# A change to a kernel

A Trainium2 kernel in raw Bass. Each change is traced through the code before it is run; then its result is given, and at the end why.

## The inputs

From the reference program:

~~~python
kernel_name = 'mk_perceiver_d1_seqx_r4_9c2898'
~~~

The reference program's inputs, by name, type and shape:

~~~text
x: float32 [16, 64, 1024]
ctx_4096: float32 [16, 1024, 1024]
L0_xattn_x1_scale: float32 [1]
L0_xattn_x1_zp: float32 [1]
L0_xattn_x2_scale: float32 [1]
L0_xattn_x2_zp: float32 [1]
L0_attn_Wqkv: float32 [1024, 1088]
L0_attn_Wo: float32 [1024, 1024]
L0_ffn_weight: float32 [1024, 1024]
L0_ffn_bias: float32 [1024]
L0_ffn_gate_w: float32 [8, 1024]
L0_ffn_in_channel_scale: float32 [8, 1024]
L0_ffn_out_channel_scale: float32 [8, 1024]
~~~

## The kernel

This version passes the check below. Parts that the changes do not touch are left out, as marked.

~~~python
from contextlib import ExitStack
import numpy as np
import concourse.bass as bass
from concourse import mybir
F32 = mybir.dt.float32
F16 = mybir.dt.float16
BF16 = mybir.dt.bfloat16
U8 = mybir.dt.uint8
FP8 = mybir.dt.float8e4
I16 = mybir.dt.int16
I32 = mybir.dt.int32
ALU = mybir.AluOpType
ACT = mybir.ActivationFunctionType
AX = mybir.AxisListType
P = 128
B, S, H = 16, 64, 1024
TILES = B * S // P
NH, D = 32, 32
NQKV = NH * D + 2 * D
KT = H // P
E = 8
HALF = 512
# ... lines 23 to 25 left out
C_W, C_LN, C_ATT, C_XS = 256.0, 1024.0, 16.0, 16.0
ITEMS = 8
RING = 4
# ... lines 29 to 32 left out
UNITS = 66
# ... lines 34 to 44 left out
class Step:
# ... lines 46 to 49 left out
    def is_step(self, *steps):
        return self.i in steps
    def use(self, name):
        return TURNS[name, self.i - (name not in ("T10", "T11", "Tk")) + 2 * (name == "T0")]
    def bank(self, name):
        return self.use(name) % 2
    def turn(self, name):
        return self.use(name) // 2
# ... lines 58 to 65 stand in the diff
            uses += of(i - 1, "PT00 PT01 PT10 PT11 Ta0 Ta1")
        uses += of(i, "T10 T11") if i < TILES else []
        uses += of(i - 1, "T20 T21")
        uses += of(i, "Tk") if i < TILES else []
        uses += of(i - 1, "rl rT is0 is1")
    return {use: n for n, use in enumerate(uses)}
TURNS = turns()
class Chain:
    def __init__(self, e, sem):
        self.e, self.sem, self.n = e, sem, 0
    def link(self, ins):
        ins.then_inc(self.sem, 1)
        self.n += 1
        self.e.wait_ge(self.sem, self.n)
# ... lines 80 to 84 left out
def at_least(e, sem, value):
    if value > 0:
        e.wait_ge(sem, value)
def build(nc, x, context, wqkv, wo, w_t, bias, quant_in, small_in, scales_in, alibi, out):
    ctx = ExitStack()
    with ctx:
        def sb(name, shape, dt):
            return ctx.enter_context(nc.sbuf_tensor(name, shape, dt))
        def sem(name):
            return ctx.enter_context(nc.semaphore(name))
        Wqkv = [sb(f"Wqkv_{p}", [P, KT, NQKV], F16) for p in ("hi", "lo")]
        Wo_hl = sb("Wo", [P, 2, KT, H], F16)
        Wo = [Wo_hl[:, p] for p in range(2)]
# ... lines 98 to 105 left out
        sign_sb, lower_sb, pair_sb = small_sb[0:4 * E, 0:1], small_sb[0:4 * E, 1:2], small_sb[:, 2:4]
        scales = sb("scales", [4 * E, 2, H], F16)
# ... lines 108 to 123 left out
        X = [sb(f"X{k}", [P, H], F32) for k in range(XBUFS)]
        XL = sb("XL", [P, H], F32)
        a16 = sb("a16", [P, H], F16)
        aq = a16[:, :].bitcast(I16)
        aT = sb("aT", [P, KT, P], F16)
        T16 = [sb(f"T16_{p}", [P, KT, P], F16) for p in ("hi", "lo")]
        XS = [sb(f"XS_{p}", [P, KT, P], F16) for p in ("hi", "lo")]
        ln2T = sb("ln2T", [P, KT, P], F32)
        attT = [sb(f"attT_{p}", [P, KT, P], F16) for p in ("hi", "lo")]
        k_sb = sb("k_sb", [P, P], F32)
        qT = [sb(f"qT_{p}", [P, 2, KT, S], F16) for p in ("hi", "lo")]
        kbd = [sb(f"kbd_{p}", [P, 2, 2 * S], F16) for p in ("hi", "lo")]
        vbd = [sb(f"vbd_{p}", [P, 2, UNITS], F16) for p in ("hi", "lo")]
        Pr = sb("Pr", [P, 2, NH // 2 * S], F32)
        PT = [sb(f"PT_{p}", [P, 2, HALF], F16) for p in ("hi", "lo")]
        tok = sb("tok", [P, H], F32)
        st = [sb(f"st{k}", [P, 2, 6], F32) for k in range(3)]
        small = sb("small", [P, 21], F32)
        mv = [small[:, 2 * k:2 * k + 2] for k in range(3)]
        rstd = [small[:, 6 + 2 * k:8 + 2 * k] for k in range(3)]
        rowsum = small[:, 15:17]
        rs = small[:, 17:21]
        mx = sb("mx", [P, 2, 16], F32)
        rcp = sb("rcp", [P, 4, 2], F32)
        rt = sb("rt", [P, 4 * E], F32)
        rstack = sb("rstack", [P, 4, E], F16)
        rT = sb("rT", [4 * E, P], F16)
        C = ctx.enter_context(nc.psum_tensor("C", [P, 2, HALF], F32))
        T = ctx.enter_context(nc.psum_tensor("T", [P, 2, HALF], F32))
        R = ctx.enter_context(nc.psum_tensor("R", [P, 4, HALF], F32))
        s_quant = sem("s_quant")
        s_const = sem("s_const")
# ... lines 156 to 159 left out
        s_rf = [sem(f"s_rf{k}") for k in range(RING)]
        s_lw = [sem(f"s_lw{k}") for k in range(KT)]
        s_x = [sem(f"s_x{k}") for k in range(2)]
        s_scales = sem("s_scales")
        s_out = sem("s_out")
        s_init = sem("s_init")
        s_prep = sem("s_prep")
        s_whi = sem("s_whi")
# ... lines 168 to 182 left out
        s_qT = sem("s_qT")
        s_k = sem("s_k")
        s_vhi = sem("s_vhi")
        s_v = sem("s_v")
        s_Tk = sem("s_Tk")
        s_khi = sem("s_khi")
        s_qhi = sem("s_qhi")
        s_qlo = sem("s_qlo")
        s_sc = sem("s_sc")
# ... lines 192 to 197 left out
        s_pv = sem("s_pv")
        s_an = sem("s_an")
        s_Ta = sem("s_Ta")
# ... lines 201 to 229 left out
        def uses(t, c):
# ... lines 231 to 233 left out
        def weight_piece(k):
            return ring[:, k, :].rearrange("p (k n) -> p k n", k=2)
        def subtract_max(e, t, h, b):
            rows = Pr[:, b, h * HALF:(h + 1) * HALF].rearrange("p (g k) -> p g k", k=S)
            e.wait_ge(s_mx, t * 4 + 2 * h + b + 1)
            e.tensor_tensor(rows, rows, mx[:, b, 8 * h:8 * h + 8].unsqueeze(2).broadcast_to([P, 8, S]),
                            ALU.subtract).then_inc(s_sub[b], 1)
        def ln1_out(s):
            return tok if s.is_step(2) else XL
        def attT_half(part, h):
# ... lines 244 to 250 stand in the diff
            def load_piece(slot, use, dst, src):
                at_least(e, s_rf[slot], use)
                e.dma_start(dst, src).then_inc(s_ld[slot], 16)
            def load_context(t, first, count):
                for c in range(first, first + count):
                    pair, b = divmod(c, 2)
                    src = ctx_v[t * 2 + b:t * 2 + b + 1, :, 2 * pair:2 * pair + 2, :]
                    load_piece(c % RING, uses(t, c),
# ... lines 259 to 265 left out
            def first_half(s):
# ... lines 267 to 278 left out
                if s.is_step(0):
                    for k in range(KT):
                        e.dma_start(wqkv_raw[k], wqkv_v[:, k, :]).then_inc(s_lw[k], 16)
                    e.dma_start(small_sb[:, :], small_in).then_inc(s_const, 16)
                    for k in range(2):
                        e.dma_start(scales_raw[k], scales_in[:, k, :]).then_inc(s_scales, 16)
                if s.is_step(1):
# ... lines 286 to 289 left out
                    e.dma_start(bias_sb[:, :], bias.rearrange("(o n) -> o n", o=1)
                                .broadcast_to([P, H])).then_inc(s_bias, 16)
            run_steps(first_half, lambda s: None)
            e.wait_ge(s_out, 16 * TILES)
        dq = 1.0 / (C_W * C_LN)
        @block.gpsimd
        def _(e):
            chain = Chain(e, s_pool)
            link = chain.link
            e.memset(rs[:, 3:4], 0.0).then_inc(s_warm, 1)
            e.memset(bfill[:, BRING * H // 2:], BASE_PAIR).then_inc(s_fill, 1)
            for m in (ident, ident_h):
                link(e.memset(m[:, :], 0.0))
                link(e.affine_select(out=m[:, :], in_=m[:, :], compare_op=ALU.not_equal,
                                     fill=1.0, base=0, pattern=[[-1, P]], channel_multiplier=1))
            for m in vbd:
                link(e.memset(m[:, :, :], 0.0))
            for h in range(2):
                link(e.memset(vbd[0][h * S:(h + 1) * S, :, 2 * D + h:2 * D + h + 1], 1.0))
            for k, value in enumerate((-0.5, EPS)):
                link(e.memset(consts[:, k:k + 1], value))
            e.nop().then_inc(s_init, 1)
            def inv_std(k, t):
                e.wait_ge(s_st[k], t + 1)
                link(e.tensor_tensor(rstd[k][:, 0:1], mv[k][:, 1:2], consts[:, 1:2], ALU.add))
                e.tensor_tensor(rstd[k][:, 1:2], rstd[k][:, 0:1], consts[:, 0:1], ALU.pow)\
                    .then_inc(s_rstd[k], 1)
            def with_row_sum(t):
                e.wait_ge(s_row, t + 1)
# ... lines 319 to 336 stand in the diff
                e.wait_ge(s_xl2, m + 1)
                x_m = X[m % XBUFS]
                e.tensor_tensor(x_m[:, :], x_m[:, :], bias_sb[:, :], ALU.add).then_inc(s_x2b, 1)
            def total(t, n):
                cols, x_t = slice(n * HALF, (n + 1) * HALF), X[t % XBUFS]
                e.wait_ge(s_fe, t * 2 + n + 1)
# ... lines 343 to 353 stand in the diff
                inv_std(0, 1)
                with_row_sum(1)
            def step_1():
# ... lines 357 to 370 stand in the diff
                total(0, 1)
            def first_half(s):
                if s.is_step(1):
# ... lines 374 to 379 left out
                total(s.i - 2, 0)
                total(s.i - 2, 1)
            def second_half(s):
# ... lines 383 to 390 stand in the diff
                    inv_std(1, s.i)
                if s.next:
                    inv_std(0, s.i + 1)
                if s.middle:
                    if not s.is_step(2):
                        inv_std(2, s.i - 1)
                    with_bias(s.i - 1)
                if s.next:
                    with_row_sum(s.i + 1)
            run_steps(first_half, second_half)
        @block.scalar
        def _(e):
            def hi_part(dst, src, scale, done):
                e.activation(dst, src, ACT.Identity, scale=scale).then_inc(done, 1)
            def load_x(t):
                if t < XBUFS:
                    e.wait_ge(s_prep, 3)
# ... lines 408 to 410 left out
            def conv(t, c):
                slot, use = c % RING, uses(t, c)
                e.wait_ge(s_ld[slot], (use + 1) * 16)
                before = (t - 1) * 4 + 4 if c < 2 else (t - 1) * 4 + c // 2 + 1
                at_least(e, s_ctx, before if c < BRING else t * 4 + 1)
                e.activation(b8[:, c % BRING, :], ring[:, slot, :], ACT.Identity, scale=qR2,
                             bias=qZ2).then_inc(s_rf[slot], 1)
            def wqkv_hi(first, count):
                for k in range(first, first + count):
                    e.wait_ge(s_lw[k], 16)
                    e.activation(Wqkv[0][:, k, :], wqkv_raw[k], ACT.Identity, scale=C_W).then_inc(s_whi, 1)
            def wo_hi(k):
                e.wait_ge(s_ld[k], (weight_uses("wo") + 1) * 16)
                if k == 0:
                    e.wait_ge(s_wlo, KT)
                e.activation(Wo[0][:, 2 * k:2 * k + 2, :], weight_piece(k), ACT.Identity, scale=C_W)\
                    .then_inc(s_whi, 1)
            def sign(k):
                e.wait_ge(s_ld[k], (weight_uses("ffn") + 1) * 16)
                e.activation(sgn[:, 2 * k:2 * k + 2, :], weight_piece(k), ACT.Sign, scale=1.0,
                             saturate=False).then_inc(s_rf[k], 1)
# ... lines 432 to 452 left out
            def ta_hi(s, h):
                m = s.i - 1
                e.wait_ge(s_Ta, m * 2 + h + 1)
# ... lines 456 to 459 left out
            def t1_hi(s, c):
                e.wait_ge(s_T1, s.i * 2 + c + 1)
                if c == 0:
                    at_least(e, s_qT, s.i * 2)
                hi_part(T16[0][:, 4 * c:4 * c + 4, :].rearrange("p k t -> p (k t)"),
                        T[:, s.bank(f"T1{c}"), :], C_LN, s_t1hi)
            def k_copy(s):
                e.wait_ge(s_kv, s.i + 1)
                at_least(e, s_Tk, s.i)
                e.activation(k_sb[:, :].rearrange("p (r d) -> p r d", r=4),
                             C[:, 0, 0:D].unsqueeze(1).broadcast_to([P, 4, D]), ACT.Identity,
                             scale=dq).then_inc(s_k, 1)
            def v_copy(s):
                e.wait_ge(s_kv, s.i + 1)
                at_least(e, s_pv, s.i * 4)
                for b in range(2):
                    for h in range(2):
                        last = e.activation(vbd[0][h * S:(h + 1) * S, b, h * D:(h + 1) * D],
                                            C[b * S:(b + 1) * S, 0, D:2 * D], ACT.Identity, scale=dq)
                last.then_inc(s_vhi, 1)
            def t2_copy(s, c):
                m = s.i - 1
                e.wait_ge(s_T2, m * 2 + c + 1)
# ... lines 483 to 493 stand in the diff
                    e.wait_ge(s_const, 16)
                at_least(e, s_sc, s.i * 2)
                for j in range(2):
                    last = e.activation(kbd[0][:, :, j * S:(j + 1) * S],
                                        T[:, s.bank("Tk"), 0:P].rearrange("p (b k) -> p b k", b=2),
                                        ACT.Identity, scale=pair_sb[:, j:j + 1])
                last.then_inc(s_khi, 1)
            def t0_copy(s):
                bank = s.bank("T0")
# ... lines 503 to 506 left out
            def router_exp(s):
                m = s.i - 1
                e.wait_ge(s_nmx, m + 1)
                e.activation(rt[:, E:2 * E], rt[:, 0:E], ACT.Exp, bias=rs[:, 0:1]).then_inc(s_rexp, 1)
# ... lines 511 to 526 left out
            e.wait_ge(s_prep, 1)
# ... lines 528 to 536 left out
            def step_0(s):
# ... lines 538 to 547 left out
                k_copy(s)
                q_hi(s, 0)
                q_hi(s, 1)
                k_hi(s)
                v_copy(s)
                conv(1, 4)
                conv(1, 5)
            def step_1(s, ahead):
                exp(s, 0, 0)
# ... lines 557 to 593 stand in the diff
                ta_hi(ahead, 0)
                t2_copy(s, 0)
                t2_copy(s, 1)
                conv(2, 2)
# ... lines 598 to 600 left out
                conv(2, 3)
# ... lines 602 to 680 left out
        def _(e):
            chain = Chain(e, s_dve)
            link = chain.link
            def lo_part(dst, src, hi, scale, done):
                if scale == 1.0:
                    e.tensor_tensor(dst, src, hi, ALU.subtract).then_inc(done, 1)
                else:
                    e.scalar_tensor_tensor(dst, src, scale, hi, ALU.mult, ALU.subtract)\
                        .then_inc(done, 1)
            e.memset(bfill[:, 0:BRING * H // 2], BASE_PAIR).then_inc(s_fill, 1)
# ... lines 691 to 693 left out
            e.tensor_tensor(qS12, qS1, qS2, ALU.mult).then_inc(s_prep, 1)
            e.wait_ge(s_prep, 1)
# ... lines 696 to 704 left out
            link(e.tensor_copy(zfrac[:, 1, :], qT1.broadcast_to([P, S])))
            link(e.tensor_tensor(qT2, qT1, zfrac[:, 1, 0:1], ALU.subtract))
            e.tensor_copy(zfrac[:, 2, :], qT2.broadcast_to([P, S])).then_inc(s_prep, 1)
            e.wait_ge(s_prep, 2)
            def wqkv_lo(first, count):
                for k in range(first, first + count):
                    e.wait_ge(s_whi, k + 1)
                    lo_part(Wqkv[1][:, k, :], wqkv_raw[k], Wqkv[0][:, k, :], C_W, s_wlo)
            def wo_lo(k):
# ... lines 714 to 719 stand in the diff
                for h in halves:
                    half_stats(k, src, h)
                e.sem_inc(s_step, 1)
                e.bn_aggr(mv[k][:, :], st[k][:, :, :].rearrange("p a s -> p (a s)")).then_inc(s_st[k], 1)
            def norm(k, t, dst, src, ins_done):
                e.wait_ge(s_rstd[k], t + 1)
                ins = e.tensor_scalar(dst[:, :], src[:, :], mv[k][:, 0:1], rstd[k][:, 1:2],
                                      ALU.subtract, ALU.mult)
# ... lines 728 to 734 stand in the diff
                link(e.tensor_scalar(tok[:, :], x_in(t)[:, :], mv[0][:, 0:1], rstd[0][:, 1:2],
                                     ALU.subtract, ALU.mult))
                between()
                at_least(e, s_T0, min(t, 2))
                at_least(e, s_aT, 16 * (t - 2))
                link(e.tensor_scalar(aq, tok[:, :], qR1, qZ1, ALU.mult, ALU.add))
                link(e.tensor_scalar(aq, aq, 0.0, 255.0, ALU.max, ALU.min))
                at_least(e, s_xc, t)
                e.tensor_scalar(a16[:, :], aq, qZi, None, ALU.subtract, ALU.add,
                                accum_out=rowsum[:, 0:1]).then_inc(s_a, 1)
                e.wait_ge(s_a, t + 1)
                e.tensor_scalar(rowsum[:, 1:2], rowsum[:, 0:1], qKf, qC, ALU.add, ALU.mult)\
                    .then_inc(s_row, 1)
# ... lines 748 to 752 left out
            def x1(s):
                src = X[s.i % XBUFS]
                e.wait_ge(s_ctx, s.i * 4 + 4)
                e.wait_ge(s_xc, s.i + 1)
                e.scalar_tensor_tensor(src[:, :], C[:, :, :].rearrange("p a n -> p (a n)"), qS12,
                                       src[:, :], ALU.mult, ALU.add).then_inc(s_x1, 1)
                e.wait_ge(s_x1, s.i + 1)
                stats(1, src)
            def norm1(s):
                if s.is_step(2):
                    e.wait_ge(s_Ta, 4)
                elif s.back:
                    e.wait_ge(s_y, (s.i - 1) * 2)
                norm(1, s.i, ln1_out(s), X[s.i % XBUFS], lambda ins: ins.then_inc(s_xl1, 1))
            def t1_lo(s, c):
                bank = s.bank(f"T1{c}")
                e.wait_ge(s_t1hi, s.i * 2 + c + 1)
                sl = slice(4 * c, 4 * c + 4)
                lo_part(T16[1][:, sl, :].rearrange("p k t -> p (k t)"), T[:, bank, :],
                        T16[0][:, sl, :].rearrange("p k t -> p (k t)"), C_LN, s_free[bank])
            def v_lo(s):
                e.wait_ge(s_vhi, s.i + 1)
                for b in range(2):
                    for h in range(2):
                        at = (slice(h * S, (h + 1) * S), b, slice(h * D, (h + 1) * D))
                        last = e.scalar_tensor_tensor(vbd[1][at], C[b * S:(b + 1) * S, 0, D:2 * D],
                                                      1.0 / (C_W * C_LN), vbd[0][at],
# ... lines 780 to 788 stand in the diff
                for j in range(2):
                    at = (slice(None), slice(None), slice(j * S, (j + 1) * S))
                    last = e.scalar_tensor_tensor(kbd[1][at], T[:, bank, 0:P]
                                                  .rearrange("p (b k) -> p b k", b=2),
                                                  pair_sb[:, j:j + 1], kbd[0][at],
                                                  ALU.mult, ALU.subtract)
                last.then_inc(s_free[bank], 1)
            def scores_in(t, h, b):
                e.wait_ge(s_sc, t * 2 + b + 1)
# ... lines 798 to 801 left out
                e.scalar_tensor_tensor(Pr[:, b, cols], R[:, 2 * b + h, :], SCALE, alibi_sb[:, cols],
                                       ALU.mult, ALU.add).then_inc(s_stt, 1)
            def row_max(t, h, b):
                e.wait_ge(s_stt, t * 4 + 2 * h + b + 1)
                e.tensor_reduce(mx[:, b, 8 * h:8 * h + 8], Pr[:, b, h * HALF:(h + 1) * HALF]
                                .rearrange("p (g k) -> p g k", k=S), AX.X, ALU.max).then_inc(s_mx, 1)
            def pt_lo(s, h, b):
                bank = s.bank(f"PT{h}{b}")
                e.wait_ge(s_pthi, (s.i - 1) * 4 + 2 * h + b + 1)
                lo_part(PT[1][:, b, :], T[:, bank, :], PT[0][:, b, :], 1.0, s_free[bank])
            def attn_rows(s, h, b):
                n = (s.i - 1) * 4 + 2 * h + b
                e.wait_ge(s_pv, n + 1)
                at_least(e, s_an, n)
                u = R[:, 2 * b + h, 0:4 * UNITS].rearrange("p (u w) -> p u w", w=UNITS)
                link(e.reciprocal(rcp[:, :, :], u[:, :, 2 * D:UNITS]))
                o = tok[:, (2 * b + h) * 256:(2 * b + h + 1) * 256]
                e.tensor_tensor(o.rearrange("p (u h d) -> p u h d", u=4, h=2),
                                u[:, :, 0:2 * D].rearrange("p u (h d) -> p u h d", h=2),
                                rcp[:, :, :].unsqueeze(3).broadcast_to([P, 4, 2, D]),
                                ALU.mult).then_inc(s_an, 1)
            def ta_lo(s, h):
                bank = s.bank(f"Ta{h}")
                e.wait_ge(s_tahi, (s.i - 1) * 2 + h + 1)
                for b in range(2):
                    last = e.scalar_tensor_tensor(
                        attT_half(1, h)[:, b, :, :],
                        T[:, bank, b * 256:(b + 1) * 256].rearrange("p (g t) -> p g t", t=S),
                        C_ATT, attT_half(0, h)[:, b, :, :], ALU.mult, ALU.subtract)
                last.then_inc(s_free[bank], 1)
            def x2(s, n):
# ... lines 833 to 836 left out
                e.scalar_tensor_tensor(x_m[:, cols], project_to(m, n), 1.0 / (C_W * C_ATT), x_m[:, cols],
                                       ALU.mult, ALU.add).then_inc(s_x2, 1)
# ... lines 839 to 852 left out
            def router_max(s):
                m, bank = s.i - 1, s.bank("rl")
                e.wait_ge(s_rl, m + 1)
                e.tensor_copy(rt[:, 0:E], T[:, bank, 0:E]).then_inc(s_free[bank], 1)
                e.wait_ge(s_free[bank], s.turn("rl") + 1)
                e.tensor_reduce(rs[:, 0:1], rt[:, 0:E], AX.X, ALU.max, negate=True).then_inc(s_nmx, 1)
# ... lines 859 to 879 left out
            def result(s, n):
# ... lines 881 to 884 left out
                e.scalar_tensor_tensor(XL[:, cols], R[:, 2 + n, :], 1.0 / C_XS, XL[:, cols],
                                       ALU.mult, ALU.mult).then_inc(s_fe, 1)
# ... lines 887 to 925 left out
            def step_0(s):
                x1(s)
                norm1(s)
# ... lines 929 to 932 left out
                q_lo(s, 0)
                q_lo(s, 1)
                k_lo(s)
                v_lo(s)
# ... lines 937 to 964 stand in the diff
                pt_lo(ahead, 0, 0)
                pt_lo(ahead, 0, 1)
                x2(s, 1)
                attn_rows(ahead, 0, 0)
                norm2(s)
                attn_rows(ahead, 0, 1)
                pt_lo(ahead, 1, 0)
                pt_lo(ahead, 1, 1)
# ... lines 973 to 978 stand in the diff
                xs(s, 0)
                xs(s, 1)
                xs_lo(s, 0)
                xs_lo(s, 1)
                x2(ahead, 0)
                x1(ahead)
                x2(ahead, 1)
                norm1(ahead)
# ... lines 987 to 1048 left out
        def _(e):
            e.wait_ge(s_init, 1)
            e.wait_ge(s_prep, 2)
            uneven = e.alloc_register("uneven")
            e.reg_load(uneven, zflag[0:1, 0:1])
            low, high = range(KT // 2), range(KT // 2, KT)
            def k_low(ks):
                return ks[0] == 0
# ... lines 1057 to 1062 left out
            def split_product(dst, lhs, rhs, first, last):
                e.matmul(dst, lhs[0], rhs[0], start=first, stop=False)
                e.matmul(dst, lhs[0], rhs[1], start=False, stop=False)
                return e.matmul(dst, lhs[1], rhs[0], start=False, stop=last)
            def t0(s):
                bank = bank_for(s, "T0")
                e.wait_ge(s_a, s.i + 2)
                for k in range(KT):
                    at = slice(k * P, (k + 1) * P)
                    last = e.transpose(T[:, bank, :].bitcast(F16)[:, at], a16[:, at], ident_h[:, :])
                last.then_inc(s_T0, 1)
            def context(t, pair, s=None):
# ... lines 1075 to 1084 left out
                e.wait_ge(s_rf[c % RING], uses(t, c) + 1)
# ... lines 1086 to 1100 left out
            def transposes(s, name, blocks, done):
                bank = bank_for(s, name)
                for n, src in enumerate(blocks):
                    last = e.transpose(T[:, bank, n * P:(n + 1) * P], src, ident[:, :])
                last.then_inc(done, 1)
            def t1(s):
                e.wait_ge(s_xl1, s.i + 1)
                for c in range(2):
                    transposes(s, f"T1{c}", [ln1_out(s)[:, k * P:(k + 1) * P]
                                             for k in range(4 * c, 4 * c + 4)], s_T1)
            def kv(s, ks=range(KT)):
                if k_low(ks):
                    emptied(s, "T10")
                    emptied(s, "T11")
                    e.wait_ge(s_x1, s.i + 1)
                for k in ks:
                    if s.is_step(0):
                        e.wait_ge(s_wlo, k + 1)
                    last = split_product(C[:, 0, 0:2 * D], [t[:, k, :] for t in T16],
                                         [w[:, k, H:NQKV] for w in Wqkv], k == 0, k == KT - 1)
                if ks[-1] == KT - 1:
# ... lines 1122 to 1134 stand in the diff
                                 skip_group_check=True)
                        e.matmul(dst, hi, rows[1], start=False, stop=False, skip_group_check=True)
                        last = e.matmul(dst, lo, rows[0], start=False, stop=k == KT - 1,
                                        skip_group_check=True)
                if ks[-1] == KT - 1:
                    last.then_inc(s_qT, 1)
            def tk(s):
                e.wait_ge(s_k, s.i + 1)
                transposes(s, "Tk", [k_sb[:, :]], s_Tk)
            def scores(s, b):
# ... lines 1145 to 1150 stand in the diff
                    for x, y in ((0, 0), (0, 1), (1, 0)):
                        for r in range(2):
                            rows = slice(64 * r, 64 * r + 64)
                            lhs = qT[x][rows, b, 2 * pair:2 * pair + 2, :].rearrange("p g t -> p (g t)")
                            last = e.matmul(R[:, 2 * b + r, pair * P:(pair + 1) * P], lhs,
                                            kbd[y][rows, b, :], start=x + y == 0, stop=x == 1)
                last.then_inc(s_sc, 1)
            def pt(s, h, b):
# ... lines 1159 to 1162 left out
                at = 4 * h * P
                transposes(s, f"PT{h}{b}", [Pr[:, b, at + n * P:at + (n + 1) * P] for n in range(4)],
                           s_PT)
            def pv(s, h, b):
                m = s.i - 1
                emptied(s, f"PT{h}{b}")
                if h == 0 and b == 0:
                    e.wait_ge(s_v, m + 1)
                    if m > 1:
                        e.wait_ge(s_ose, m)
                    else:
                        e.wait_ge(s_stt, m * 4 + 4)
                if b == 1 and m > 1:
                    e.wait_ge(s_fe, (m - 1) * 2 + h + 1)
                for n in range(4):
                    dst = R[:, 2 * b + h, n * UNITS:(n + 1) * UNITS]
                    lhs = [p[:, b, n * P:(n + 1) * P] for p in PT]
                    last = split_product(dst, lhs, [v[:, b, :] for v in vbd], True, True)
                last.then_inc(s_pv, 1)
            def ta(s, h):
                e.wait_ge(s_an, (s.i - 1) * 4 + 2 * h + 2)
                transposes(s, f"Ta{h}", [tok[:, b * HALF + n * P:b * HALF + (n + 1) * P]
                                         for b in range(2) for n in (2 * h, 2 * h + 1)], s_Ta)
# ... lines 1186 to 1194 stand in the diff
                    emptied(s, "Ta1")
                for k in ks:
                    if s.is_step(1) and n == 0:
                        e.wait_ge(s_rf[k // 2], weight_uses("wo") + 1)
                    last = split_product(project_to(s.i - 1, n), [t[:, k, :] for t in attT],
                                         [w[:, k, n * HALF:(n + 1) * HALF] for w in Wo],
                                         k == 0, k == KT - 1)
                if k == KT - 1:
                    last.then_inc(s_wo, 1)
# ... lines 1204 to 1209 left out
            def router(s):
# ... lines 1211 to 1213 left out
                for k in range(KT):
                    last = e.matmul(T[:, bank, 0:E], ln2T[:, k, :], gate_sb[:, k, :],
                                    start=k == 0, stop=k == KT - 1)
                last.then_inc(s_rl, 1)
# ... lines 1218 to 1223 left out
            def inscale(s, c):
                bank = bank_for(s, f"is{c}")
                if c == 0:
                    emptied(s, "rT")
                    if s.is_step(1):
                        e.wait_ge(s_prep, 3)
                for k in range(4):
                    at = (4 * c + k) * P
                    last = e.matmul(T[:, bank, k * P:(k + 1) * P], insc[:, at:at + P], rT[:, :],
                                    start=True, stop=True)
                last.then_inc(s_is, 1)
            def outscale(s, n):
                emptied(Step(s.i - 1), f"is{n}")
                if s.is_step(2):
                    e.wait_ge(s_x2, 3 + n)
                    e.wait_ge(s_an, 8)
# ... lines 1240 to 1247 left out
            def ffn(s, n, ks):
                for k in ks:
                    for part in range(2):
                        last = e.matmul(R[:, 2 + n, :], XS[part][:, k, :],
                                        sgn[:, k, n * HALF:(n + 1) * HALF],
                                        start=k == 0 and part == 0, stop=k == KT - 1 and part == 1)
                if k == KT - 1:
                    last.then_inc(s_ffn, 1)
# ... lines 1256 to 1259 left out
            def step_0(s):
# ... lines 1261 to 1264 left out
                for k in range(KT):
                    kv(s, [k])
                    query(s, 0, [k])
                    query(s, 1, [k])
                tk(s)
                scores(s, 0)
                scores(s, 1)
                context(1, 0, s)
                context(1, 1)
            def step_1(s, ahead):
                context(1, 2)
# ... lines 1276 to 1294 stand in the diff
                project(s, 1, low)
                project(s, 0, high)
                pt(ahead, 0, 0)
                pt(ahead, 0, 1)
# ... lines 1299 to 1305 stand in the diff
                t2(s)
# ... lines 1307 to 1321 stand in the diff
                ffn(ahead, 0, low)
                outscale(ahead, 1)
                ffn(ahead, 0, high)
                t1(ahead)
                ffn(ahead, 1, low)
                ffn(ahead, 1, high)
# ... lines 1328 to 1414 left out
def kernel(**inputs):
# ... lines 1416 to 1423 left out
    scales = [np.asarray(inputs[n]) for n in ("L0_ffn_in_channel_scale", "L0_ffn_out_channel_scale")]
# ... lines 1425 to 1434 left out
~~~

## The check

Each version is built for the chip and then run in the instruction-level simulator with its race detector on. The run must end, and the outputs must be finite and agree with the reference within bounds. A version can fail by a data race, a semaphore race, a deadlock, NaN or inf, wrong values, a read of memory that it has not written, or a refusal by the build. The simulator fills memory that was never written with NaN and refuses most reads of bytes that still belong to an earlier tile.

## Change 1, to the kernel above

~~~diff
--- before.py
+++ after.py
@@ -58,8 +58,9 @@
 def turns():
     def of(t, names):
         return [(n, t) for n in names.split()]
-    uses = of(0, "T0") + of(1, "T0") + of(0, "T10 T11 Tk PT00 PT01 PT10 PT11 Ta0")
-    uses += of(1, "T10 T11") + of(0, "Ta1") + of(1, "Tk PT00 PT01 PT10 PT11 Ta0")
+    uses = of(0, "T0") + of(1, "T0") + of(0, "T10 T11 Tk PT00 PT01")
+    uses += of(1, "T10 T11") + of(0, "PT10 PT11 Ta0") + of(1, "Tk") + of(0, "Ta1")
+    uses += of(1, "PT00 PT01 PT10 PT11 Ta0")
     uses += of(0, "T20 T21 rl") + of(1, "Ta1") + of(0, "rT is0 is1")
     for i in range(2, TILES + 1):
         if i > 2:
@@ -244,7 +245,11 @@
             return attT[part][:, 4 * h:4 * h + 4, :].rearrange("p g (b t) -> p b g t", b=2)
         scales_raw = [X[2 + k][0:4 * E, :] for k in range(2)]
         def project_to(m, n):
-            return C[:, n, :] if m == 0 else R[:, n, :]
+            return C[:, 1 - n, :] if m == 0 else R[:, n, :]
+        def query_to(i, n):
+            return C[:, n, :] if i == 1 else R[:, 2 + n, :]
+        def queries_at(i, n):
+            return 2 * i + 1 + (1 - n if i == 1 else n)
         block = ctx.enter_context(nc.Block())
         @block.sync
         def _(e):
@@ -319,18 +324,6 @@
                 x_t = X[t % XBUFS]
                 e.tensor_tensor(x_t[:, :], x_t[:, :], rowsum[:, 1:2].broadcast_to([P, H]), ALU.add)\
                     .then_inc(s_xc, 1)
-            def scales_by_part():
-                e.wait_ge(s_const, 16)
-                e.wait_ge(s_scales, 32)
-                for k in range(2):
-                    part, raw = scales[:, k, :], scales_raw[k]
-                    link(e.tensor_copy(part, raw))
-                    link(e.tensor_tensor(part, part, sign_sb.broadcast_to([4 * E, H]), ALU.mult))
-                    link(e.tensor_tensor(raw, raw, lower_sb.broadcast_to([4 * E, H]), ALU.mult))
-                    last = e.tensor_tensor(part, part, raw, ALU.add)
-                    if k == 0:
-                        link(last)
-                last.then_inc(s_prep, 1)
             def with_bias(m):
                 if m == 0:
                     e.wait_ge(s_bias, 16)
@@ -343,11 +336,6 @@
                 if n == 0:
                     e.wait_ge(s_x2b, t + 1)
                 e.tensor_tensor(x_t[:, cols], x_t[:, cols], XL[:, cols], ALU.add).then_inc(s_y, 1)
-            def wo_lo(k):
-                e.wait_ge(s_whi, KT + k + 1)
-                hi, lo = (w[:, 2 * k:2 * k + 2, :] for w in Wo)
-                link(e.tensor_scalar(weight_piece(k), weight_piece(k), C_W, None, ALU.mult))
-                e.tensor_tensor(lo, weight_piece(k), hi, ALU.subtract).then_inc(s_rf[k], 1)
             def entry():
                 inv_std(0, 0)
                 with_row_sum(0)
@@ -357,14 +345,12 @@
                 subtract_max(e, 0, 0, 1)
                 subtract_max(e, 0, 1, 1)
                 inv_std(1, 1)
-                wo_lo(0)
                 inv_std(0, 2)
-                wo_lo(2)
-                with_row_sum(2)
                 subtract_max(e, 1, 0, 1)
                 subtract_max(e, 1, 1, 1)
                 inv_std(2, 0)
                 with_bias(0)
+                with_row_sum(2)
                 inv_std(1, 2)
                 inv_std(2, 1)
                 total(0, 0)
@@ -383,8 +369,7 @@
                 if s.is_step(-1):
                     return entry()
                 if s.is_step(0):
-                    inv_std(1, 0)
-                    return scales_by_part()
+                    return inv_std(1, 0)
                 if s.is_step(1):
                     return
                 if s.front and not s.is_step(2):
@@ -483,11 +468,10 @@
                 hi_part(ln2T[:, 4 * c:4 * c + 4, :].rearrange("p k t -> p (k t)"),
                         T[:, s.bank(f"T2{c}"), :], 1.0, s_free[s.bank(f"T2{c}")])
             def q_hi(s, c):
-                e.wait_ge(s_qT, s.i * 2 + c + 1)
-                if c == 0:
-                    at_least(e, s_sc, s.i * 2)
+                e.wait_ge(s_qT, queries_at(s.i, c))
+                at_least(e, s_sc, s.i * 2)
                 hi_part(qT[0][:, :, 4 * c:4 * c + 4, :].rearrange("p b g t -> p b (g t)"),
-                        R[:, 2 + c, :].rearrange("p (b q) -> p b q", b=2), dq, s_qhi)
+                        query_to(s.i, c).rearrange("p (b q) -> p b q", b=2), dq, s_qhi)
             def k_hi(s):
                 e.wait_ge(s_Tk, s.i + 1)
                 if s.is_step(0):
@@ -557,37 +541,37 @@
                 exp(s, 0, 1)
                 conv(1, 6)
                 conv(1, 7)
+                wo_hi(0)
                 pt_hi(s, 0, 0)
                 pt_hi(s, 0, 1)
+                wo_hi(1)
                 exp(s, 1, 0)
                 exp(s, 1, 1)
+                t1_hi(s, 0)
+                t1_hi(s, 1)
                 load_x(2)
+                wo_hi(2)
+                k_copy(s)
+                v_copy(s)
                 pt_hi(s, 1, 0)
                 pt_hi(s, 1, 1)
+                wo_hi(3)
+                sign(0)
                 ta_hi(s, 0)
-                wo_hi(0)
-                t1_hi(s, 0)
-                t1_hi(s, 1)
-                wo_hi(1)
-                k_copy(s)
-                v_copy(s)
+                q_hi(s, 1)
+                k_hi(s)
+                sign(1)
                 ta_hi(s, 1)
-                wo_hi(2)
-                wo_hi(3)
                 q_hi(s, 0)
-                k_hi(s)
-                sign(0)
-                sign(1)
-                q_hi(s, 1)
                 sign(2)
+                sign(3)
                 exp(ahead, 0, 0)
                 exp(ahead, 0, 1)
-                sign(3)
+                conv(2, 0)
                 pt_hi(ahead, 0, 0)
                 pt_hi(ahead, 0, 1)
                 exp(ahead, 1, 0)
                 exp(ahead, 1, 1)
-                conv(2, 0)
                 conv(2, 1)
                 pt_hi(ahead, 1, 0)
                 pt_hi(ahead, 1, 1)
@@ -714,6 +698,17 @@
                 e.wait_ge(s_whi, KT + k + 1)
                 hi, lo = (w[:, 2 * k:2 * k + 2, :] for w in Wo)
                 lo_part(lo, weight_piece(k), hi, C_W, s_rf[k])
+            def scales_by_part():
+                e.wait_ge(s_const, 16)
+                e.wait_ge(s_scales, 32)
+                for k in range(2):
+                    part, raw = scales[:, k, :], scales_raw[k]
+                    link(e.tensor_copy(part, raw))
+                    link(e.tensor_scalar(part, part, sign_sb, None, ALU.mult))
+                    last = e.scalar_tensor_tensor(part, raw, lower_sb, part, ALU.mult, ALU.add)
+                    if k == 0:
+                        link(last)
+                last.then_inc(s_prep, 1)
             def half_stats(k, src, h):
                 link(e.bn_stats(st[k][:, h, :], src[:, h * HALF:(h + 1) * HALF]))
             def stats(k, src, halves=(0, 1)):
@@ -728,7 +723,7 @@
                 ins_done(ins)
             def norm0(t, between=lambda: None):
                 if t > 1:
-                    e.wait_ge(s_Ta, (t - 1) * 2)
+                    e.wait_ge(s_Ta, max((t - 1) * 2, 4))
                 if t == 3:
                     e.wait_ge(s_T1, 6)
                 e.wait_ge(s_rstd[0], t + 1)
@@ -780,9 +775,9 @@
                                                       ALU.mult, ALU.subtract)
                 last.then_inc(s_v, 1)
             def q_lo(s, c):
-                e.wait_ge(s_qhi, s.i * 2 + c + 1)
+                e.wait_ge(s_qhi, queries_at(s.i, c))
                 hi, lo = (t[:, :, 4 * c:4 * c + 4, :].rearrange("p b g t -> p b (g t)") for t in qT)
-                lo_part(lo, R[:, 2 + c, :].rearrange("p (b q) -> p b q", b=2), hi, dq, s_qlo)
+                lo_part(lo, query_to(s.i, c).rearrange("p (b q) -> p b q", b=2), hi, dq, s_qlo)
             def k_lo(s):
                 bank = s.bank("Tk")
                 e.wait_ge(s_khi, s.i + 1)
@@ -937,28 +932,30 @@
                 softmax_in(0)
             def step_1(s, ahead):
                 softmax_rest(0)
+                scales_by_part()
+                x1(s)
                 pt_lo(s, 0, 0)
-                x1(s)
+                norm1(s)
                 pt_lo(s, 0, 1)
-                attn_rows(s, 0, 0)
-                attn_rows(s, 0, 1)
-                norm1(s)
-                pt_lo(s, 1, 0)
-                pt_lo(s, 1, 1)
-                ta_lo(s, 0)
-                attn_rows(s, 1, 0)
-                attn_rows(s, 1, 1)
+                wo_lo(0)
                 t1_lo(s, 0)
                 t1_lo(s, 1)
                 wo_lo(1)
+                attn_rows(s, 0, 0)
+                attn_rows(s, 0, 1)
                 v_lo(s)
+                pt_lo(s, 1, 0)
+                pt_lo(s, 1, 1)
+                wo_lo(2)
+                ta_lo(s, 0)
+                q_lo(s, 1)
+                k_lo(s)
+                attn_rows(s, 1, 0)
+                attn_rows(s, 1, 1)
+                wo_lo(3)
                 ta_lo(s, 1)
+                q_lo(s, 0)
                 stats0(2)
-                norm0(2)
-                q_lo(s, 0)
-                k_lo(s)
-                wo_lo(3)
-                q_lo(s, 1)
                 softmax_in(1)
                 softmax_rest(1)
                 x2(s, 0)
@@ -973,6 +970,7 @@
                 ta_lo(ahead, 0)
                 attn_rows(ahead, 1, 0)
                 attn_rows(ahead, 1, 1)
+                norm0(2)
                 router_max(s)
                 router_probs(s)
                 ta_lo(ahead, 1)
@@ -1122,13 +1120,17 @@
                     last.then_inc(s_kv, 1)
             def query(s, n, ks=range(KT)):
                 if n == 0 and k_low(ks):
-                    at_least(e, s_an, s.i * 4)
+                    if s.is_step(1):
+                        e.wait_ge(s_k, 2)
+                        e.wait_ge(s_v, 2)
+                    else:
+                        at_least(e, s_an, s.i * 4)
                 if s.is_step(2) and k_low(ks):
                     e.wait_ge(s_fe, n + 1)
                 for k in ks:
                     rows = [t[:, k, :].rearrange("p (b t) -> p b t", b=2) for t in T16]
                     for g in range(4):
-                        dst = R[:, 2 + n, :].rearrange("p (b g t) -> p g b t", b=2, t=S)[:, g]
+                        dst = query_to(s.i, n).rearrange("p (b g t) -> p g b t", b=2, t=S)[:, g]
                         at = (4 * n + g) * P
                         hi, lo = (w[:, k, at:at + P] for w in Wqkv)
                         e.matmul(dst, hi, rows[0], start=k == 0 and g == 0, stop=False,
@@ -1145,6 +1147,8 @@
                 if b == 0:
                     emptied(s, "Tk")
                     e.wait_ge(s_qlo, s.i * 2 + 2)
+                    if s.i == 1:
+                        e.wait_ge(s_an, 4)
                     if s.i > 1:
                         e.wait_ge(s_x2, s.i * 2)
                 for pair in range(4):
@@ -1186,9 +1190,8 @@
             def project(s, n, ks):
                 if k_low(ks) and n == 0:
                     emptied(s, "Ta0")
-                    if s.is_step(1):
-                        e.wait_ge(s_k, 2)
-                        e.wait_ge(s_v, 2)
+                if k_low(ks) and s.is_step(1):
+                    e.wait_ge(s_qlo, 3 + n)
                 if k_low(ks) and n == 1:
                     e.wait_ge(s_an, (s.i - 1) * 4 + 3)
                 if not k_low(ks) and n == 0:
@@ -1276,19 +1279,22 @@
                 pt(s, 0, 0)
                 pt(s, 0, 1)
                 context(1, 3)
+                t1(s)
                 pv(s, 0, 0)
                 pv(s, 0, 1)
+                kv(s)
+                query(s, 1, low)
                 pt(s, 1, 0)
                 pt(s, 1, 1)
+                query(s, 1, high)
                 ta(s, 0)
+                query(s, 0, low)
                 pv(s, 1, 0)
                 pv(s, 1, 1)
-                t1(s)
-                kv(s)
+                tk(s)
+                query(s, 0, high[:2])
                 ta(s, 1)
-                query(s, 0)
-                tk(s)
-                query(s, 1)
+                query(s, 0, high[2:])
                 project(s, 0, low)
                 scores(s, 0)
                 scores(s, 1)
@@ -1299,7 +1305,6 @@
                 project(s, 1, high)
                 pv(ahead, 0, 0)
                 pv(ahead, 0, 1)
-                context(2, 0, s)
                 pt(ahead, 1, 0)
                 pt(ahead, 1, 1)
                 ta(ahead, 0)
@@ -1307,15 +1312,16 @@
                 pv(ahead, 1, 0)
                 pv(ahead, 1, 1)
                 router(s)
+                project(ahead, 0, low)
                 ta(ahead, 1)
-                project(ahead, 0, low)
                 router_t(s)
                 inscale(s, 0)
                 inscale(s, 1)
+                project(ahead, 1, low)
+                context(2, 0, s)
                 context(2, 1)
-                project(ahead, 1, low)
+                project(ahead, 0, high)
                 context(2, 2)
-                project(ahead, 0, high)
                 context(2, 3)
                 project(ahead, 1, high)
                 outscale(ahead, 0)
~~~

### Trace

1. Hunks in order.
- `turns()`: the use order of the two T banks for tiles 0 and 1.
- `project_to(0, n)` becomes `C[:, 1 - n, :]`. New `query_to` puts tile 1's queries in C, and `queries_at` gives their counts.
- Pool loses `scales_by_part` and `wo_lo(0)`, `wo_lo(2)`. `with_row_sum(2)` moves after `with_bias(0)`.
- ACT: `q_hi` source and counts change. `step_1` is reordered: `t1_hi`, `k_copy`, `v_copy` move ahead of `pt_hi(s, 1, 0)`, and `wo_hi`, `sign`, `q_hi` are spread out.
- DVE: gains `scales_by_part` and all four `wo_lo`. `norm0` waits `s_Ta` for `max((t - 1) * 2, 4)`, `q_lo` counts change, `step_1` is reordered, `norm0(2)` moves late.
- PE: waits change in `query`, `scores`, `project`. `step_1` is reordered: `t1`, `kv` and parts of `query` come before `pv(s, 1, 0)`, and `context(2, 0, s)` moves late.

2. T bank turns. The indices run T0 0,1; T10 2; T11 3; Tk 4; PT00 5; PT01 6; T10(1) 7; T11(1) 8; PT10 9; PT11 10; Ta0 11; Tk(1) 12; Ta1 13; PT00(1) 14. PE issues pt00, pt01, t1, pt10, pt11, ta0, tk, ta1, pt(ahead): the same order. DVE releases bank 1 in the order `pt_lo(0,0)`, `t1_lo(0)`, `pt_lo(1,0)`, `ta_lo(0)`, `ta_lo(1)`, and bank 0 as `pt_lo(0,1)`, `t1_lo(1)`, `pt_lo(1,1)`, `k_lo`. Parity and turn agree.

3. Query counts. In step 0, query 0 finishes before query 1, and `queries_at(0, n)` is 1, 2. In step 1, `query(s, 1, high)` ends first and raises `s_qT` to 3; `query(s, 0, high[2:])` raises it to 4. `queries_at(1, 1)` is 3 and `queries_at(1, 0)` is 4. The slice `high[:2]` is k = 4, 5, so its last k is not 7 and there is no early increment. ACT and DVE both take c = 1 before c = 0, so `s_qhi` and `s_qlo` match too.

4. Does a query overwrite C too early? `query(s, 1, low)` writes bank C1 after `kv` has waited for `s_x1` at 2, so x1 has read C. `query(s, 0, low)` writes C0, where k and v lie, and its `start` clears that bank's bits. It waits for `s_k` 2 and `s_v` 2, so both ACT copies and `v_lo` have read. `project(s, 0)` writes C1 after `s_qlo` 3, and `project(s, 1)` writes C0 after `s_qlo` 4. No overlap remains.

5. `scales_by_part` on DVE. Copy and multiply are linked. The last operation reads fp32 `raw`, a `[32, 1]` pointer scalar and fp16 `part`, all starting at partition 0, a legal form. `s_prep` still reaches 3 in total. ACT's `load_x(2)` waits for 3 after `t1_hi`, and DVE reaches the scales before `norm1`, so that wait is served.

6. The moved ACT calls in `step_1`, s.i = 1. The new stretch is `exp(s, 1, 1)`, `t1_hi(s, 0)`, `t1_hi(s, 1)`, `load_x(2)`, `wo_hi(2)`, `k_copy(s)`, `v_copy(s)`, `pt_hi(s, 1, 0)`, `pt_hi(s, 1, 1)`. What does each copy wait for?
- `t1_hi` waits for `s_T1` 3 and 4 and `s_qT` 2. PE's `t1(s)` follows `context(1, 3)` and needs only `norm1` and the releases of PT00 and PT01. Served.
- `k_copy` waits for `s_kv` 2 and `s_Tk` 1. PE's `kv(s)` comes after `pv(s, 0, 1)`. Served.
- `v_copy` waits for `s_kv` 2 and then `at_least(e, s_pv, s.i * 4)`, which is `s_pv >= 4`. The diff leaves this line alone.

7. Who brings `s_pv` to 4? Only `pv` increments it, once per call through `last.then_inc(s_pv, 1)`. Tile 0 is handled with m = s.i - 1 = 0, so its four calls all stand in step 1: `pv(s, 0, 0)`, `pv(s, 0, 1)`, `pv(s, 1, 0)`, `pv(s, 1, 1)`. The DVE side counts alike: `attn_rows` waits for `(s.i - 1) * 4 + 2 * h + b + 1`, that is 1 to 4 in this step. Step 0 therefore adds nothing, and when ACT reaches `v_copy` the value can be at most 2 unless the h = 1 calls have run.

8. Can the h = 1 calls run while ACT stands in `v_copy`? `pv(s, 1, 0)` begins with `emptied(s, "PT10")`, whose release comes from DVE's `pt_lo(s, 1, 0)`. That waits `e.wait_ge(s_pthi, (s.i - 1) * 4 + 2 * h + b + 1)` = 3. The third `s_pthi` is `pt_hi(s, 1, 0)`, which ACT issues after `v_copy`; only `pt_hi(s, 0, 0)` and `pt_hi(s, 0, 1)` came before. So ACT waits for `s_pv` 4, PE for the release of PT10, DVE for `s_pthi` 3, and ACT would have to give it. The loop closes.

9. A second loop through the same line: PE's `query(s, 0, low)` now waits for `s_v` 2 and stands before `pv(s, 1, 0)`. `s_v` 2 comes from `v_lo`, which waits for `s_vhi` 2, the increment of that same `v_copy`. DVE also places `v_lo(s)` ahead of `pt_lo(s, 1, 0)`, so it stops even earlier, at `s_vhi`. Each engine's stream is in program order, so no schedule lets `pt_hi(s, 1, 0)` or `pv(s, 1, 0)` pass. In the old order, `v_copy` followed both `pt_hi(s, 1, *)` calls and `query(s, 0)` followed both `pv(s, 1, *)` calls, so the count of 4 could be met.

10. Remaining places. `norm0(2)` waits for `s_Ta` 4; PE's `ta(ahead, 1)` needs `s_an` 8, which the DVE calls before it give, and bank 0 from `t2_copy`. tok is then safe. Pool's `with_row_sum(2)` after `with_bias(0)` needs `norm2`, which precedes `norm0(2)`. The place where the transpose into `aT` for tile 2 is issued is left out, so its wait on `s_a` cannot be judged. `scores` in step 1 waits for `s_an` 4 before writing R, which covers tile 0's reads.

11. Weighing. Banks, counts and C reuse hold up. The wait in `v_copy` cannot be met in its new position on any schedule, and it is reached early in step 1, before any output is stored. No race was found before it, and the operand forms look legal. The forecast is a deadlock, with ACT at `s_pv >= 4`, PE at `s_v >= 2` or the PT10 release, and DVE at `s_vhi >= 2`.

Verdict before the run: it deadlocks (chance of passing: 3 in 100).

### Result

The version deadlocked.

~~~text
DeadlockException: Deadlock detected!
simulate(): machine quiescent with 35 timeline(s) still parked — deadlock:
  core 0 I-107: parked on SemWait { wait: SyncWait { sync_type: semaphore, id: 111, ant_name: Some("s_rf2"), wait_mode: sem_ge_imm, wait_value: Some(5), wait_reg: None }, receive_overhead_ns: 0 }
  core 0 I-1425: parked on SemWait { wait: SyncWait { sync_type: semaphore, id: 149, ant_name: Some("s_vhi"), wait_mode: sem_ge_imm, wait_value: Some(2), wait_reg: None }, receive_overhead_ns: 7 }
  core 0 I-280: parked on SemWait { wait: SyncWait { sync_type: semaphore, id: 131, ant_name: Some("s_st0"), wait_mode: sem_ge_imm, wait_value: Some(3), wait_reg: None }, receive_overhead_ns: 35 }
[cut]
~~~

## Trying a fix

Steps 7 to 9 found it: the parked `s_vhi` >= 2 is DVE's `v_lo`; the message is cut before any `s_pv` line. `s_rf2` >= 5 likely awaits `wo_lo(2)` behind it. Tile 1's V chain must follow tile 0's last `pv` on all three engines.

~~~diff
--- before.py
+++ after.py
@@ -553,7 +553,7 @@
                 wo_hi(2)
                 k_copy(s)
-                v_copy(s)
                 pt_hi(s, 1, 0)
                 pt_hi(s, 1, 1)
+                v_copy(s)
                 wo_hi(3)
                 sign(0)
@@ -944,7 +944,7 @@
                 attn_rows(s, 0, 0)
                 attn_rows(s, 0, 1)
-                v_lo(s)
                 pt_lo(s, 1, 0)
                 pt_lo(s, 1, 1)
+                v_lo(s)
                 wo_lo(2)
                 ta_lo(s, 0)
@@ -1289,8 +1289,8 @@
                 query(s, 1, high)
                 ta(s, 0)
-                query(s, 0, low)
                 pv(s, 1, 0)
                 pv(s, 1, 1)
                 tk(s)
+                query(s, 0, low)
                 query(s, 0, high[:2])
                 ta(s, 1)
~~~

`pt_hi`, `pt_lo` and both h = 1 `pv` calls now precede `v_copy`, so `s_pv` reaches 4, then `s_vhi` and `s_v` reach 2 and `query(s, 0, low)` proceeds. Bank releases keep their order, and no wait or buffer changes. The main risk is hidden: the late `norm0(2)` may starve a left-out wait on `s_a`, or a left-out context wait may clash with the moved `context(2, 0, s)`. Passing is somewhat more likely than not. Chance of passing: 66 in 100.

The patched version passed the check.

The pass confirms that the reordering lifts the deadlock; the patched version was not run on a chip. It cures the fault: `v_copy(s)` keeps its wait for 4 and all four `pv` calls can run first. It gives up the place of tile 1's V copies and `query(s, 0, low)` ahead of the h = 1 `pv` calls, a place that the wait for 4 rules out. That query need not follow `tk(s)` too; the three hunks were never tested apart. The cause's "must follow" holds only while `vbd` is one pair. The `s_a` and context risks named in the forecast were guesses at left-out lines.

## Why change 1 failed

The deciding rule comes from the code: each engine's stream runs in program order, so a wait cannot be met by an increment that depends on an instruction queued behind it. Before the change, the order of the calls kept tile 0's last use of `vbd` ahead of tile 1's copy.

A chip would hang too (not run): the Trainium skill's hang page lists an unsatisfiable set of semaphore waits as a cause.

The trace in hindsight. The verdict before the run was right. Steps 7 and 8 decided it, and step 9 correctly places DVE at the wait that the message prints.

Step 1 is false in "gains `scales_by_part` and all four `wo_lo`": DVE already called `wo_lo(1)` and `wo_lo(3)`, and gains `wo_lo(0)` and `wo_lo(2)`.

Steps 2 and 8 rest partly on the left-out bodies of `bank_for` and `emptied`. Step 10's open point on the tile-2 transpose was not settled by the deadlock; the patched version's pass answers it for the simulator, since the patch leaves `norm0(2)` where the change put it.

To carry over. When a wait is moved earlier in one engine's stream, such as the reuse wait of a copy into a single-buffered operand, recount it: every increment it needs must be reachable without an instruction queued behind it on that engine.
